# A change to a kernel

A Trainium2 kernel in raw Bass. Each change is traced through the code before it is run; then its result is given, and at the end why.

## The inputs

From the reference program:

~~~python
kernel_name = 'mk_seq_preln_d1_jaxref_r4_bfeaa9'
_drawn_inputs = setup_inputs
def setup_inputs(seed: int=0):
    np.random.seed(seed)
    _w = jnp.asarray
    def _L0_attn_setup():
        import jax, jax.numpy as jnp
        import numpy as np
        from jax import lax
        DIM = 256
        B, N = (4, 1024)
        def _rmsnorm(x, gamma):
            scale = jnp.asarray(x.shape[-1], x.dtype) ** 0.5
            norm = jnp.sqrt(jnp.sum(x * x, axis=-1, keepdims=True))
            return x / jnp.maximum(norm, 1e-12) * scale * gamma
        key = jax.random.key(seed)
        k1, k2 = jax.random.split(key)
        x = jax.random.normal(k1, (B, N, DIM), dtype=jnp.float32)
        w_qkva = jax.random.normal(k2, (3 * DIM, DIM), dtype=jnp.float32) * DIM ** (-0.5)
        gamma = jnp.ones((DIM,), dtype=jnp.float32)
        return {'x': x, 'w_qkva': w_qkva, 'gamma': gamma}
    _L0_attn_in = _L0_attn_setup()
    def _L0_ffn_setup():
        import jax, jax.numpy as jnp
        import numpy as np
        D_MODEL = 256
        HIDDEN = 1024
        NUM_ROUTED = 7
        TOP_K = 2
        def _swiglu(x_flat, wg, wu, wd):
            g = jnp.einsum('nd,edh->enh', x_flat, wg)
            u = jnp.einsum('nd,edh->enh', x_flat, wu)
            h = jax.nn.silu(g) * u
            return jnp.einsum('enh,ehd->end', h, wd)
        key = jax.random.key(seed)
        ks = jax.random.split(key, 8)
        s = 0.02
        return {'x': jax.random.normal(ks[0], (4, 512, D_MODEL), jnp.float32), 'router_w': jax.random.normal(ks[1], (NUM_ROUTED, D_MODEL), jnp.float32) * s, 'w_gate': jax.random.normal(ks[2], (NUM_ROUTED, D_MODEL, HIDDEN), jnp.float32) * s, 'w_up': jax.random.normal(ks[3], (NUM_ROUTED, D_MODEL, HIDDEN), jnp.float32) * s, 'w_down': jax.random.normal(ks[4], (NUM_ROUTED, HIDDEN, D_MODEL), jnp.float32) * s, 'sw_gate': jax.random.normal(ks[5], (1, D_MODEL, HIDDEN), jnp.float32) * s, 'sw_up': jax.random.normal(ks[6], (1, D_MODEL, HIDDEN), jnp.float32) * s, 'sw_down': jax.random.normal(ks[7], (1, HIDDEN, D_MODEL), jnp.float32) * s}
    _L0_ffn_in = _L0_ffn_setup()
    _d = {'L0_attn_x': _L0_attn_in['x'], 'L0_attn_w_qkva': _L0_attn_in['w_qkva'], 'L0_attn_gamma': _L0_attn_in['gamma'], 'L0_ffn_router_w': _L0_ffn_in['router_w'], 'L0_ffn_w_gate': _L0_ffn_in['w_gate'], 'L0_ffn_w_up': _L0_ffn_in['w_up'], 'L0_ffn_w_down': _L0_ffn_in['w_down'], 'L0_ffn_sw_gate': _L0_ffn_in['sw_gate'], 'L0_ffn_sw_up': _L0_ffn_in['sw_up'], 'L0_ffn_sw_down': _L0_ffn_in['sw_down']}
    _x0 = _d['L0_attn_x']
    _d['L0_attn_x'] = jax.random.normal(jax.random.fold_in(jax.random.key(seed), 1), (4, 1024, 256), dtype=_x0.dtype)
    del _x0
    return _d
def setup_inputs(seed=0):
    import zlib
    import numpy as np
    out = dict(_drawn_inputs(seed))
    spreads = {'L0_attn_gamma': (1.0, 0.2)}
    factors = {'L0_ffn_router_w': 4.691,
     'L0_ffn_w_gate': 3.991,
     'L0_ffn_w_up': 3.944,
     'L0_ffn_w_down': 3.948,
     'L0_ffn_sw_gate': 2.85,
     'L0_ffn_sw_up': 2.817,
     'L0_ffn_sw_down': 2.818}
    for name, (base, spread) in spreads.items():
        noise = np.random.default_rng([zlib.crc32(name.encode()), seed]).standard_normal(out[name].shape)
        drawn = base * np.exp(spread * noise) if base else spread * noise
        out[name] = jnp.asarray(drawn.astype(out[name].dtype))
    for name, factor in factors.items():
        out[name] = (out[name] * factor).astype(out[name].dtype)
    return out
~~~

## The kernel

This version passes the check below. Parts that the changes do not touch are left out, as marked.

~~~python
from contextlib import ExitStack
import concourse.bass as bass
from concourse import mybir
F32 = mybir.dt.float32
F32R = mybir.dt.float32r
I32 = mybir.dt.int32
ALU = mybir.AluOpType
ACT = mybir.ActivationFunctionType
AX_X = mybir.AxisListType.X
P = 128
SLOT = 256
EPS = 1e-5
TINY2 = 1e-24
LOWEST = -3.0e38
def preln_scan_moe_kernel(nc, x, w_qkva, gamma, router_w, w_gate, w_up, w_down,
                          sw_gate, sw_up, sw_down, out):
    B, S, D = x.shape
    E, _, H = w_gate.shape
    N = B * S
    TILES = N // P
    BT = S // P
    CH = 512
    CT = CH // P
    KD = D // P
    JH = H // P
    EP = 8
    TOP = 2
    ST = SLOT // P
    SHARED = N // SLOT
    SA = SHARED // 2
    SBN = SHARED - SA
    ROUTED = (TOP * N + E * (SLOT - 1)) // SLOT
    ROUTED += ROUTED % 2
    THR = N // SLOT
    ZEROS = 4
    PAIRS = JH // 2
    WPART = KD * H
# ... lines 38 to 40 left out
    z_dram = nc.dram_tensor("z_rows", [N, D], F32).ap()
    sorted_dram = nc.dram_tensor("sorted_rows", [ROUTED * SLOT, D], F32).ap()
    y_dram = nc.dram_tensor("expert_rows", [ROUTED * SLOT, D], F32).ap()
    BK = 32
    NBK = P // BK
    LD = 16 * NBK
    def piece_of(dram, slot, a):
        v = dram.rearrange("(s b j) (a c) -> s a j b c", b=SLOT // BK, j=BK, a=NBK)
        return v[bass.ds(slot, 1), a].rearrange("s j b c -> (s j) b c")
    def rows_of(dram, slot):
        return dram.rearrange("(s t p) d -> s p t d", p=P, t=ST)[bass.ds(slot, 1)].rearrange(
            "a p t d -> p (a t) d")
    with ExitStack() as ctx:
        base = [(nc.sbuf_base + 31) // 32 * 32]
        def place(name, shape, dtype=F32, at=None):
            free = 4
            for n in shape[1:]:
                free *= n
            if at is None:
                at = base[0]
                base[0] += (free + 31) // 32 * 32
            return nc.alloc_sbuf_tensor_at(name, shape, dtype, offset=at), at
        def sb(name, shape, dtype=F32, at=None):
            return place(name, shape, dtype, at)[0]
        resid = sb("resid", [P, TILES, D])
        raw = sb("raw", [P, 3, WPART])
        w_hi, w_lo, w_at = [], [], []
        for b in range(2):
# ... lines 69 to 71 left out
            w_lo.append(sb(f"w_lo{b}", [P, 3, WPART], F32R))
        h_hi, h_at = place("h_hi", [P, JH, SLOT], F32R)
        h_lo = sb("h_lo", [P, JH, SLOT], F32R)
        xs_hi, xs_at = place("xs_hi", [P, 2, KD, SLOT], F32R)
        xs_lo = sb("xs_lo", [P, 2, KD, SLOT], F32R)
        x_rows, rows_at = place("x_rows", [P, 2, SLOT // BK, KD * BK])
        y_rows = sb("y_rows", [P, 2, ST, D])
        silu = sb("silu", [P, 2, 2, SLOT])
        h32 = sb("h32", [P, 2, 2, SLOT])
        z_all = sb("z_all", [P, TILES, D], at=w_at[1])
        hT_at = w_at[1] + 4 * TILES * D
        hT_hi = sb("hT_hi", [P, 2, KD, CH], F32R, at=hT_at)
        hT_lo = sb("hT_lo", [P, 2, KD, CH], F32R, at=hT_at + 8 * KD * CH)
        a_sb = sb("a_sb", [P, 2, KD, CH], at=h_at)
        y_sb = sb("y_sb", [P, 2, KD, CH], at=h_at + 8 * KD * CH)
        w_nat = sb("w_nat", [P, 3 * KD, D], at=h_at)
        wT_32 = sb("wT_32", [P, KD, 3 * D], at=h_at + 8 * KD * CH)
        wT_hi = sb("wT_hi", [P, KD, 3 * D], F32R, at=rows_at + 8 * ST * D)
        wT_lo = sb("wT_lo", [P, KD, 3 * D], F32R, at=rows_at + 8 * ST * D + 12 * KD * D)
        zT = [sb("zT", [P, KD, CH], at=xs_at)] * (TILES // CT - 3) + [
            sb("zT_5", [P, KD, CH], at=hT_at + 8 * KD * CH), sb("zT_6", [P, KD, CH], at=hT_at),
            sb("zT_7", [P, KD, CH], at=hT_at + 4 * KD * CH)]
        incl = sb("incl", [P, EP, TILES], at=hT_at + 8 * KD * CH)
        cmp = sb("cmp", [P, EP, THR], at=hT_at + 8 * KD * CH + 1024)
        owner_c = sb("owner_c", [1, ROUTED, E], at=hT_at + 8 * KD * CH + 2048)
        GR = 8
        got = sb("got", [P, GR, TOP, D], at=w_at[0])
        ident = sb("ident", [P, P])
        below = sb("below", [P, P])
        ones = sb("ones", [P, P])
        zeros = sb("zeros", [P, D])
        eps = sb("eps", [P, CT])
        power = sb("power", [P, CT])
        r_nat = sb("r_nat", [E, D])
        rT = sb("rT", [P, KD, EP])
        g_nat = sb("g_nat", [KD, P])
        gT = sb("gT", [P, KD])
        stats1 = sb("stats1", [P, CT, 6])
        stats2 = sb("stats2", [P, CT, 6])
        mv1 = sb("mv1", [P, TILES, 2])
        mv2 = sb("mv2", [P, TILES, 2])
        scale1 = sb("scale1", [P, TILES])
        bias1 = sb("bias1", [P, TILES])
        scale2 = sb("scale2", [P, TILES])
        bias2 = sb("bias2", [P, TILES])
        p_var, p_rstd, p_len = (sb(n, [P, CT]) for n in ("p_var", "p_rstd", "p_len"))
        state = sb("state", [P, KD])
        iota_i = sb("iota_i", [P, 64], I32)
        iota_f = sb("iota_f", [P, 64])
        DESC, SLOTS, THRS = iota_f[:, 0:EP], iota_f[0:1, EP:EP + ROUTED], iota_f[:, 48:48 + THR]
        assert EP + ROUTED <= 48 and THR <= 16
        logits = sb("logits", [P, TILES, EP])
        first = sb("first", [P, TOP, TILES, EP])
        tmp = sb("tmp", [P, TILES, EP])
        count = sb("count", [P, EP, TILES])
# ... lines 127 to 139 left out
        ps = ctx.enter_context(nc.psum_tensor("ps", [P, 8, 512], F32))
        def sem(name):
            return ctx.enter_context(nc.semaphore(name))
        NC = N // CH
        x_in = [sem(f"x_in{g}") for g in range(NC)]
        small_in = sem("small_in")
        raw_in = [sem(f"raw_in{k}") for k in range(3)]
        consts = sem("consts")
        pool_step = sem("pool_step")
        dve_step = sem("dve_step")
        warm = sem("warm")
        prep = sem("prep")
        prep_done = sem("prep_done")
        wT_split = sem("wT_split")
        mv1_ready, mv2_ready = sem("mv1_ready"), sem("mv2_ready")
        scaled1 = sem("scaled1")
        h_ready1 = sem("h_ready1")
        hT_psum = sem("hT_psum")
        hT_rounded = sem("hT_rounded")
        hT_split = sem("hT_split")
        a_psum, kv_psum, q_psum = sem("a_psum"), sem("kv_psum"), sem("q_psum")
        a_ready = sem("a_ready")
        y_ready = sem("y_ready")
        o_ready = sem("o_ready")
# ... lines 164 to 188 left out
        gated = sem("gated")
        hhi_ready = sem("hhi_ready")
        h_ready = sem("h_ready")
        down_psum = sem("down_psum")
        down_free = sem("down_free")
        y_out = [sem("y_out0"), sem("y_out1")]
        got_in = [sem(f"got_in{k}") for k in range(GR)]
        mixed = sem("mixed")
        outs = sem("outs")
        POOL_LO = (0, 2)
        NB0 = SA + ROUTED
        def place_of(j, p):
            return j * ST + (p % ST + p // ST * (TILES // 2))
        block = ctx.enter_context(nc.Block())
        def raw_rows(gate, up, down):
            return (gate.rearrange("(p k) h -> p k h", p=P), up.rearrange("(p k) h -> p k h", p=P),
                    down.rearrange("(j p) d -> p j d", p=P))
        raw_v = [raw[:, 0, :].rearrange("p (k h) -> p k h", k=KD),
                 raw[:, 1, :].rearrange("p (k h) -> p k h", k=KD),
                 raw[:, 2, :].rearrange("p (j d) -> p j d", j=JH)]
        @block.sync
        def _(sp):
            for g in range(NC):
                sp.dma_start(resid[:, g * CT:(g + 1) * CT, :], x_t[:, g * CT:(g + 1) * CT, :]
                             ).then_inc(x_in[g], 16)
                if g == 0:
                    sp.wait_ge(small_in, 48)
            def load_x(n, slot, dram, par, at):
                sp.wait_ge(xT_psum, n + 1)
                for a in range(NBK):
                    sp.dma_start(x_rows[a * BK:(a + 1) * BK, par, :, :], piece_of(dram, slot, a)
                                 ).then_inc(x_ld[par], 16)
# ... lines 221 to 223 left out
            def store_z(g):
                sp.wait_ge(z_ready, g + 1)
                sp.dma_start(z_v[g], z_all[:, g * CT:(g + 1) * CT, :]).then_inc(z_out[g], 16)
            sp.wait_ge(zeros_made, 1)
            rows = sorted_dram.rearrange("(z k p) d -> z p k d", p=P, z=ZEROS)
# ... lines 229 to 237 left out
            def load_w(sources, m):
                for k, src in enumerate(sources):
                    sp.wait_ge(wlo_ready[k], m)
                    sp.dma_start(raw_v[k], src).then_inc(raw_in[k], 16)
            def load_expert(r, m):
                e = sp.value_load(owner[0:1, bass.ds(r, 1)], min_val=0, max_val=E - 1)
                def of(w):
                    return w[bass.ds(e, 1)].rearrange("a r c -> (a r) c")
                load_w(raw_rows(of(w_gate), of(w_up), of(w_down)), m)
# ... lines 247 to 267 left out
            def store(j):
                sp.wait_ge(mixed, j * (2 * TOP * ST) + 2 * TOP * ST)
                for half in range(2):
                    if half:
                        sp.wait_ge(down_free, j + (NB0 + 2))
                    t0 = j * ST + half * (TILES // 2)
                    sp.dma_start(out_t[:, bass.ds(t0, ST), :], resid[:, bass.ds(t0, ST), :]
                                 ).then_inc(outs, 16)
# ... lines 276 to 286 left out
        def _(pool):
            made = [0]
            def own(ins):
                made[0] += 1
                ins.then_inc(pool_step, 1)
            def step(ins):
                own(ins)
                pool.wait_ge(pool_step, made[0])
            own(pool.memset(ident[:, :], 0.0))
            own(pool.memset(below[:, :], 1.0))
            own(pool.memset(ones[:, :], 1.0))
            own(pool.memset(eps[:, :], EPS))
            own(pool.memset(power[:, :], -0.5))
            own(pool.iota(iota_i[:, 0:EP], pattern=[[-1, EP]], base=EP, channel_multiplier=0))
            own(pool.iota(iota_i[:, EP:48], pattern=[[1, 48 - EP]], base=0, channel_multiplier=0))
            own(pool.iota(iota_i[:, 48:64], pattern=[[SLOT, 16]], base=0, channel_multiplier=0))
            pool.wait_ge(pool_step, made[0])
            pool.affine_select(out=ident[:, :], in_=ident[:, :], compare_op=ALU.not_equal, fill=1.0,
                               base=0, pattern=[[-1, P]], channel_multiplier=1).then_inc(consts, 1)
            pool.affine_select(out=below[:, :], in_=below[:, :], compare_op=ALU.is_gt, fill=0.0,
                               base=0, pattern=[[1, P]], channel_multiplier=-1).then_inc(consts, 1)
            pool.tensor_copy(iota_f[:, :], iota_i[:, :]).then_inc(consts, 1)
            def inv_sqrt(out, a):
                step(pool.tensor_tensor(out, a, power[:, :], ALU.pow))
            def scales1(g):
                ts = slice(g * CT, (g + 1) * CT)
                pool.wait_ge(mv1_ready, g + 1)
                var, mean = mv1[:, ts, 1], mv1[:, ts, 0]
                step(pool.tensor_tensor(p_var[:, :], var, eps[:, :], ALU.add))
                inv_sqrt(p_rstd[:, :], p_var[:, :])
                step(pool.tensor_tensor(p_len[:, :], var, p_rstd[:, :], ALU.mult))
                step(pool.tensor_tensor(p_len[:, :], p_len[:, :], p_rstd[:, :], ALU.mult))
                step(pool.tensor_scalar(p_len[:, :], p_len[:, :], float(D), TINY2, ALU.mult, ALU.max))
                inv_sqrt(p_var[:, :], p_len[:, :])
                step(pool.tensor_tensor(p_var[:, :], p_var[:, :], p_rstd[:, :], ALU.mult))
                step(pool.tensor_scalar(scale1[:, ts], p_var[:, :], float(D) ** 0.5, None, ALU.mult))
                step(pool.tensor_tensor(p_len[:, :], mean, scale1[:, ts], ALU.mult))
                pool.tensor_scalar(bias1[:, ts], p_len[:, :], -1.0, None, ALU.mult
                                   ).then_inc(scaled1, 1)
                pool.wait_ge(scaled1, g + 1)
            def scales2(g):
                ts = slice(g * CT, (g + 1) * CT)
                pool.wait_ge(mv2_ready, g + 1)
                step(pool.tensor_tensor(p_var[:, :], mv2[:, ts, 1], eps[:, :], ALU.add))
                inv_sqrt(scale2[:, ts], p_var[:, :])
                step(pool.tensor_tensor(p_len[:, :], mv2[:, ts, 0], scale2[:, ts], ALU.mult))
                pool.tensor_scalar(bias2[:, ts], p_len[:, :], -1.0, None, ALU.mult
                                   ).then_inc(scaled2, 1)
                pool.wait_ge(scaled2, g + 1)
            def split_lo(k, m, buf):
                pool.wait_ge(whi_ready[k], m + 1)
                pool.tensor_tensor(w_lo[buf][:, k, :], raw[:, k, :], w_hi[buf][:, k, :].bitcast(F32),
                                   ALU.subtract).then_inc(wlo_ready[k], 1)
            pool.wait_ge(pool_step, made[0])
            for g in range(4):
# ... lines 342 to 353 left out
            for t in range(TILES):
                for k in range(TOP):
                    pool.indirect_dma_start(
                        sorted_dram, bass.IndirectOffsetOnAxis(ap=pos[:, k, t:t + 1], axis=0),
                        z_all[:, t, :], None, bounds_check=ROUTED * SLOT - 1).then_inc(scat, 16)
            for k in POOL_LO:
                split_lo(k, 1, 1)
# ... lines 361 to 366 left out
            for i in range(TILES // GR):
                for r in range(GR):
                    t = place_of(i * 2 + r // (2 * ST), r % (2 * ST))
                    if i:
                        j = (i - 1) * 2 + r // (2 * ST)
                        pool.wait_ge(mixed, 2 * TOP * ST * j + 2 * ST + r % (2 * ST) + 1)
                    for k in range(TOP):
                        pool.indirect_dma_start(
                            got[:, r, k, :], None, y_dram,
                            bass.IndirectOffsetOnAxis(ap=pos[:, k, t:t + 1], axis=0),
                            bounds_check=ROUTED * SLOT - 1).then_inc(got_in[r], 16)
        @block.scalar
        def _(act):
            for k, (dst, src) in enumerate((
                    (w_nat[:, :, :], w_qkva.rearrange("(e p) d -> p e d", p=P)),
                    (g_nat[:, :], gamma.rearrange("(k p) -> k p", p=P)),
                    (r_nat[:, :], router_w))):
                act.dma_start(dst, src).then_inc(small_in, 16)
            def h_rows(g):
                act.wait_ge(scaled1, g + 1)
                for t in range(g * CT, (g + 1) * CT):
                    last = act.activation(z_all[:, t, :], resid[:, t, :], ACT.Identity,
                                          scale=scale1[:, t:t + 1], bias=bias1[:, t:t + 1])
                last.then_inc(h_ready1, 1)
            act.wait_ge(consts, 3)
            act.activation(gT[:, :], ones[:, 0:KD], ACT.Sigmoid).then_inc(warm, 1)
            h_rows(0)
            act.wait_ge(prep, 1)
            act.wait_ge(warm, 1)
            act.activation(gT[:, :], ps[:, 6, 0:KD], ACT.Copy).then_inc(prep_done, 1)
            act.activation(rT[:, :, 0:E], ps[:, 7, 0:KD * E].rearrange("p (k e) -> p k e", k=KD),
                           ACT.Copy).then_inc(prep_done, 1)
            act.wait_ge(prep_done, 1)
            for k in range(KD):
                act.activation(wT_32[:, k, :].rearrange("p (a n) -> p a n", a=2),
                               ps[:, 2 * k:2 * k + 2, 0:3 * P], ACT.Copy,
                               scale=gT[:, k:k + 1]).then_inc(prep_done, 1)
            act.wait_ge(prep_done, 2 + KD)
            act.activation(wT_hi[:, :, :], wT_32[:, :, :], ACT.Copy).then_inc(prep_done, 1)
            def x_hi(n, par):
                act.wait_ge(xT_psum, n + 3)
                act.activation(xs_hi[:, par, :, :], ps[:, 6, :].rearrange("p (k n) -> p k n", k=KD),
                               ACT.Copy).then_inc(xhi_ready, 1)
            def z_rows(g):
                act.wait_ge(scaled2, g + 1)
                for t in range(g * CT, (g + 1) * CT):
                    last = act.activation(z_all[:, t, :], resid[:, t, :], ACT.Identity,
                                          scale=scale2[:, t:t + 1], bias=bias2[:, t:t + 1])
                last.then_inc(z_ready, 1)
            def h_hi_part(g):
                act.wait_ge(hT_psum, g + 1)
                if g >= 2:
                    act.wait_ge(q_psum, g - 1)
                act.activation(hT_hi[:, g % 2, :, :], ps[:, 0:2, :], ACT.Copy
                               ).then_inc(hT_rounded, 1)
            def zT_copy(g, bank):
                act.wait_ge(zT_psum, g + 1)
                if g >= 1:
                    act.wait_ge(lg_psum, g)
                act.activation(zT[g][:, :, :], ps[:, bank:bank + 2, :], ACT.Copy).then_inc(zT_ready, 1)
            h_hi_part(0)
            h_rows(1)
            for g in range(NC):
# ... lines 430 to 432 left out
                at = 2 + 2 * (g % 2)
                act.activation(a_sb[:, g % 2, :, :], ps[:, at:at + 2, :], ACT.Sigmoid
                               ).then_inc(a_ready, 1)
                if g + 2 < NC:
# ... lines 437 to 449 left out
            zT_copy(NC - 2, 4)
            def slot(n, u, r=None, m=None, load=None, last=False, between=()):
                for p in range(PAIRS):
                    q = n * PAIRS + p
# ... lines 454 to 466 left out
                if m is not None:
                    act.wait_ge(raw_in[2], load)
                    act.activation(w_hi[u][:, 2, :], raw[:, 2, :], ACT.Copy).then_inc(whi_ready[2], 1)
                if r is not None:
                    act.wait_ge(down_psum, n + 2)
# ... lines 472 to 478 left out
            act.wait_ge(gap_ready, 1)
            act.activation(mix_w[:, 0, :], gap[:, :], ACT.Sigmoid).then_inc(mix_ready, 1)
            act.activation(mix_w[:, 1, :], gap[:, :], ACT.Sigmoid, scale=-1.0).then_inc(mix_ready, 1)
            with act.Fori(1, SA // 2 - 1) as i:
                for u in range(2):
# ... lines 484 to 491 left out
            with act.Fori(0, SBN // 2 - 1) as i:
                for u in range(2):
                    slot(i * 2 + (NB0 + u), u)
            slot(NB0 + SBN - 2, 0)
            slot(NB0 + SBN - 1, 1, last=True)
        @block.tensor
        def _(pe):
            pe.wait_ge(consts, 3)
            pe.wait_ge(small_in, 48)
            pe.transpose(ps[:, 6, 0:KD], g_nat[:, :], ident[0:KD, 0:KD])
            for k in range(KD):
                pe.transpose(ps[:, 7, k * E:k * E + E], r_nat[:, k * P:(k + 1) * P], ident[0:E, 0:E])
            for k in range(KD):
                for e in range(3 * KD):
                    last = pe.transpose(ps[:, 2 * k + e // 3, (e % 3) * P:(e % 3 + 1) * P],
                                        w_nat[:, e, k * P:(k + 1) * P], ident[:, :])
            last.then_inc(prep, 1)
            pe.wait_ge(prep_done, 2 + KD)
            def turn(g, bank, signal):
                for kd in range(KD):
                    for k in range(CT):
                        last = pe.transpose(ps[:, bank + kd, k * P:(k + 1) * P],
                                            z_all[:, g * CT + k, kd * P:(kd + 1) * P], ident[:, :])
                last.then_inc(signal, 1)
            def turn_h(g):
                pe.wait_ge(h_ready1, g + 1)
                if g >= 1:
                    pe.wait_ge(hT_split, g)
                if g >= 4:
                    pe.wait_ge(lg_ready, g - 3)
                turn(g, 0, hT_psum)
            def turn_z(g, bank):
                pe.wait_ge(z_ready, g + 1)
                if g >= 1:
                    pe.wait_ge(lg_ready, g)
                turn(g, bank, zT_psum)
            def route(g, bank):
                pe.wait_ge(zT_ready, g + 1)
                if g >= 1:
                    pe.wait_ge(lg_ready, g)
                for k in range(CT):
                    for kd in range(KD):
                        last = pe.matmul(ps[:, bank, k * EP:k * EP + E],
                                         zT[g][:, kd, k * P:(k + 1) * P], rT[:, kd, 0:E],
                                         start=kd == 0, stop=kd == KD - 1)
                last.then_inc(lg_psum, 1)
            def project(g, part, bank, signal):
                c = g % 2
                for e in range(KD):
                    at = (part * KD + e) * P
                    terms = [(w, h, kd) for kd in range(KD)
                             for w, h in ((wT_hi, hT_hi), (wT_hi, hT_lo), (wT_lo, hT_hi))]
                    for i, (w, h, kd) in enumerate(terms):
                        last = pe.matmul(ps[:, bank + e, :], w[:, kd, at:at + P], h[:, c, kd, :],
                                         start=i == 0, stop=i == len(terms) - 1)
                last.then_inc(signal, 1)
            def turn_back(g, bank):
                pe.wait_ge(o_ready, g + 1)
                if g >= 1:
                    pe.wait_ge(res_ready, g)
                for k in range(CT):
                    for e in range(KD):
                        at = (k % 2) * D + e * P
                        last = pe.transpose(ps[:, bank + k // 2, at:at + P],
                                            y_sb[:, g % 2, e, k * P:(k + 1) * P], ident[:, :])
                last.then_inc(o_psum, 1)
            turn_h(0)
            pe.wait_ge(wT_split, 1)
            for g in range(NC):
                one = 2 + 2 * (g % 2)
                two = 6 - one
                pe.wait_ge(hT_split, g + 1)
                if g >= 1:
                    pe.wait_ge(y_ready, g)
                project(g, 2, one, a_psum)
                if g >= 1:
                    turn_back(g - 1, 6)
                if g >= 3:
                    route(g - 3, 0)
                if g >= 1:
                    pe.wait_ge(o_ready, g)
                project(g, 1, two, kv_psum)
                if g + 1 < NC:
                    turn_h(g + 1)
                pe.wait_ge(a_ready, g + 1)
                project(g, 0, one, q_psum)
                if g >= 2:
                    pe.wait_ge(hT_split, min(g + 2, NC))
                    turn_z(g - 2, 0)
            route(NC - 3, 0)
            turn_back(NC - 1, 2)
            turn_z(NC - 2, 4)
            pe.wait_ge(lg_ready, NC - 2)
            def last_route():
                pe.wait_ge(res_ready, NC)
                route(NC - 2, 7)
            def last_turn():
                pe.wait_ge(zT_ready, NC - 1)
                turn_z(NC - 1, 4)
            def ranks():
                pe.wait_ge(hot, 1)
                flat = tmp[:, :, :].rearrange("p t e -> p (t e)")
                pe.matmul(ps[:, 7, 0:TILES * EP], below[:, :], flat, start=True, stop=True)
                pe.matmul(ps[:, 7, TILES * EP:2 * TILES * EP], ones[:, :], flat, start=True, stop=True
                          ).then_inc(pre_psum, 1)
            def slot(n, u, buf, m=None, between=()):
                pe.wait_ge(x_split, n + 1)
                if m is not None:
# ... lines 600 to 602 left out
                for p in range(PAIRS):
                    q = n * PAIRS + p
                    pe.wait_ge(gated, q + 1)
                    for j in (2 * p, 2 * p + 1):
                        for part in range(2):
# ... lines 608 to 611 left out
                            for i, (w, xx, kd) in enumerate(terms):
                                last = pe.matmul(o, w[:, part, at[kd]:at[kd] + P], xx[:, u, kd, :],
                                                 start=i == 0, stop=i == len(terms) - 1)
                    last.then_inc(gu_psum, 1)
                    if p in between:
                        between[p]()
# ... lines 618 to 622 left out
                for p in range(PAIRS):
                    pe.wait_ge(h_ready, n * PAIRS + (p + 3))
                    for j in (2 * p, 2 * p + 1):
                        for t in range(ST):
                            terms = ((h_hi, hi), (h_hi, lo), (h_lo, hi))
                            for i, (hh, w) in enumerate(terms):
                                last = pe.matmul(ps[:, 4 + t, 0:D], hh[:, j, t * P:(t + 1) * P],
                                                 w[:, 2, j * D:(j + 1) * D],
                                                 start=j == 0 and i == 0,
                                                 stop=j == JH - 1 and i == len(terms) - 1)
                last.then_inc(down_psum, 1)
            for k in range(3):
                pe.wait_ge(wlo_ready[k], 1)
# ... lines 636 to 649 left out
        def _(dve):
# ... lines 651 to 653 left out
            def step(ins):
                made[0] += 1
                ins.then_inc(dve_step, 1)
                dve.wait_ge(dve_step, made[0])
# ... lines 658 to 660 left out
            step(dve.memset(keep[:, :, 0:1], 0.0))
            def statistics(g, stats, mv, signal):
                if g >= 1:
                    dve.wait_ge(signal, g)
                for k in range(CT):
                    last = dve.bn_stats(stats[:, k, :], resid[:, g * CT + k, :])
                step(last)
                for k in range(CT):
                    last = dve.bn_aggr(mv[:, g * CT + k, :], stats[:, k, :])
                last.then_inc(signal, 1)
            def statistics1(g):
                dve.wait_ge(x_in[g], 16)
                statistics(g, stats1, mv1, mv1_ready)
            def h_lo_part(g):
                dve.wait_ge(hT_rounded, g + 1)
                dve.tensor_tensor(hT_lo[:, g % 2, :, :], ps[:, 0:2, :],
                                  hT_hi[:, g % 2, :, :].bitcast(F32), ALU.subtract
                                  ).then_inc(hT_split, 1)
            def residual(g, bank=6):
                dve.wait_ge(o_psum, g + 1)
                rows = resid[:, g * CT:(g + 1) * CT, :]
                dve.tensor_tensor(rows, ps[:, bank:bank + 2, :].rearrange("p b (k d) -> p (b k) d", d=D), rows,
                                  ALU.add).then_inc(res_ready, 1)
                dve.wait_ge(res_ready, g + 1)
                statistics(g, stats2, mv2, mv2_ready)
            def take_logits(g, bank):
                dve.wait_ge(lg_psum, g + 1)
                dve.tensor_copy(logits[:, g * CT:(g + 1) * CT, 0:E],
                                ps[:, bank, 0:CT * EP].rearrange("p (k e) -> p k e", e=EP)[:, :, 0:E]
                                ).then_inc(lg_ready, 1)
            def scan(g):
# ... lines 692 to 696 left out
                for e in range(KD):
                    last = dve.tensor_tensor_scan(y_sb[:, c, e, :], a_sb[:, c, e, :], ps[:, kv + e, :],
                                                  state[:, e:e + 1] if c else 0.0, ALU.mult, ALU.add)
                last.then_inc(y_ready, 1)
                dve.wait_ge(y_ready, g + 1)
                if c == 0:
                    step(dve.tensor_copy(state[:, :], y_sb[:, c, :, CH - 1]))
            def times_q(g):
                c, q = g % 2, 2 + 2 * (g % 2)
                dve.wait_ge(q_psum, g + 1)
                dve.tensor_tensor(y_sb[:, c, :, :], ps[:, q:q + 2, :], y_sb[:, c, :, :], ALU.mult
                                  ).then_inc(o_ready, 1)
            def turn_x(n, par, nth):
                dve.wait_ge(x_ld[par], nth)
                for k in range(KD):
                    last = dve.transpose(ps[:, 6, k * SLOT:(k + 1) * SLOT].rearrange("p (b j) -> p b j", j=BK),
                                         x_rows[:, par, :, :].rearrange("p b (i k) -> p k b i", k=KD)[:, k])
                last.then_inc(xT_psum, 1)
            def x_lo(n, par):
                dve.wait_ge(xhi_ready, n + 1)
                dve.tensor_tensor(xs_lo[:, par, :, :], ps[:, 6, :].rearrange("p (k n) -> p k n", k=KD),
                                  xs_hi[:, par, :, :].bitcast(F32), ALU.subtract).then_inc(x_split, 1)
            statistics1(0)
            statistics1(1)
            dve.wait_ge(prep_done, 3 + KD)
            dve.tensor_tensor(wT_lo[:, :, :], wT_32[:, :, :], wT_hi[:, :, :].bitcast(F32), ALU.subtract
                              ).then_inc(wT_split, 1)
            h_lo_part(0)
            dve.wait_ge(wT_split, 1)
            for g in range(2, 4):
                statistics1(g)
            for g in range(NC):
                if g >= 1:
                    residual(g - 1)
                if g >= 3:
                    take_logits(g - 3, 0)
                scan(g)
                if g + 1 < NC:
                    h_lo_part(g + 1)
                else:
                    turn_x(0, 0, LD)
                    x_lo(0, 0)
# ... lines 739 to 743 left out
            def over_experts(a):
                return a.unsqueeze(2).broadcast_to([P, TILES, EP])
# ... lines 746 to 765 left out
            def rank():
# ... lines 767 to 800 left out
                dve.tensor_copy(owner[:, :], owner_f[:, :]).then_inc(routed, 1)
            def mix(j, u, nth):
                for k in range(TOP):
                    for p in range(2 * ST):
                        r = u * 2 * ST + p
                        if k == 0:
                            dve.wait_ge(got_in[r], nth)
                        else:
                            dve.wait_ge(mixed, j * (2 * TOP * ST) + (p + 1))
                        t = place_of(j, p)
                        row = resid[:, bass.ds(t, 1), :]
                        dve.scalar_tensor_tensor(out=row, in0=got[:, r, k:k + 1, :],
                                                 scalar=mix_w[:, k, bass.ds(t, 1)], in1=row,
                                                 op0=ALU.mult, op1=ALU.add).then_inc(mixed, 1)
            def split_hi(k, m, buf, load):
                dve.wait_ge(raw_in[k], load)
                dve.tensor_copy(w_hi[buf][:, k, :], raw[:, k, :]).then_inc(whi_ready[k], 1)
            def split_lo(k, m, buf, half):
                cols = slice(half * WPART // 2, (half + 1) * WPART // 2)
                dve.wait_ge(whi_ready[k], m + 1)
                ins = dve.tensor_tensor(w_lo[buf][:, k, cols], raw[:, k, cols],
                                        w_hi[buf][:, k, cols].bitcast(F32), ALU.subtract)
                if half:
                    ins.then_inc(wlo_ready[k], 1)
            def slot(n, u, nth, m=None, load=None, shared=None, back=None, between=()):
                for p in range(PAIRS):
                    q = n * PAIRS + p
# ... lines 828 to 830 left out
                    dve.tensor_tensor(h32[:, par, :, :], ps[:, 2 * par:2 * par + 2, SLOT:2 * SLOT],
                                      silu[:, par, :, :], ALU.mult).then_inc(gated, 1)
                    if m is not None and p < 2:
                        dve.wait_ge(gu_psum, n * PAIRS)
# ... lines 835 to 852 left out
                if shared is not None:
                    dve.wait_ge(down_psum, n + 2)
                    if back is not None:
                        dve.wait_ge(mixed, back * (4 * TOP * ST) + 2 * TOP * ST * (u + 1))
                    rows = resid[:, bass.ds(shared, ST), :]
                    dve.tensor_tensor(rows, ps[:, 4:6, 0:D], rows, ALU.add).then_inc(down_free, 1)
                    dve.wait_ge(down_free, n + 2)
            def choices():
                take_logits(NC - 1, 7)
                for k in range(TOP):
                    choose(k)
# ... lines 864 to 886 left out
_INS = ['L0_attn_x', 'L0_attn_w_qkva', 'L0_attn_gamma', 'L0_ffn_router_w', 'L0_ffn_w_gate',
        'L0_ffn_w_up', 'L0_ffn_w_down', 'L0_ffn_sw_gate', 'L0_ffn_sw_up', 'L0_ffn_sw_down']
def kernel(**inputs):
# ... lines 890 to 895 left out
    for name in _INS:
        a = _np.ascontiguousarray(inputs[name])
        arrays[f"in_{name}_dram"] = a
        args.append(nc.dram_tensor(f"in_{name}_dram", a.shape, _mybir.dt.from_np(a.dtype), kind="ExternalInput").ap())
    shape = inputs['L0_attn_x'].shape
    args.append(nc.dram_tensor("out_0_dram", shape, _mybir.dt.float32, kind="ExternalOutput").ap())
# ... lines 902 to 905 left out
~~~

## The check

Each version is built for the chip and then run in the instruction-level simulator with its race detector on. The run must end, and the outputs must be finite and agree with the reference within bounds. A version can fail by a data race, a semaphore race, a deadlock, NaN or inf, wrong values, a read of memory that it has not written, or a refusal by the build. The simulator fills memory that was never written with NaN and refuses most reads of bytes that still belong to an earlier tile.

## Change 1, to the kernel above

~~~diff
--- before.py
+++ after.py
@@ -85,9 +85,9 @@
         a_sb = sb("a_sb", [P, 2, KD, CH], at=h_at)
         y_sb = sb("y_sb", [P, 2, KD, CH], at=h_at + 8 * KD * CH)
         w_nat = sb("w_nat", [P, 3 * KD, D], at=h_at)
-        wT_32 = sb("wT_32", [P, KD, 3 * D], at=h_at + 8 * KD * CH)
-        wT_hi = sb("wT_hi", [P, KD, 3 * D], F32R, at=rows_at + 8 * ST * D)
-        wT_lo = sb("wT_lo", [P, KD, 3 * D], F32R, at=rows_at + 8 * ST * D + 12 * KD * D)
+        wT_32 = sb("wT_32", [P, 3, KD, D], at=h_at + 8 * KD * CH)
+        wT_hi = sb("wT_hi", [P, 3, KD, D], F32R, at=rows_at + 8 * ST * D)
+        wT_lo = sb("wT_lo", [P, 3, KD, D], F32R, at=rows_at + 8 * ST * D + 12 * KD * D)
         zT = [sb("zT", [P, KD, CH], at=xs_at)] * (TILES // CT - 3) + [
             sb("zT_5", [P, KD, CH], at=hT_at + 8 * KD * CH), sb("zT_6", [P, KD, CH], at=hT_at),
             sb("zT_7", [P, KD, CH], at=hT_at + 4 * KD * CH)]
@@ -106,15 +106,17 @@
         rT = sb("rT", [P, KD, EP])
         g_nat = sb("g_nat", [KD, P])
         gT = sb("gT", [P, KD])
+        warmed = sb("warmed", [P, 1])
         stats1 = sb("stats1", [P, CT, 6])
         stats2 = sb("stats2", [P, CT, 6])
         mv1 = sb("mv1", [P, TILES, 2])
         mv2 = sb("mv2", [P, TILES, 2])
+        var1 = sb("var1", [P, TILES])
         scale1 = sb("scale1", [P, TILES])
         bias1 = sb("bias1", [P, TILES])
         scale2 = sb("scale2", [P, TILES])
         bias2 = sb("bias2", [P, TILES])
-        p_var, p_rstd, p_len = (sb(n, [P, CT]) for n in ("p_var", "p_rstd", "p_len"))
+        p_var, p_len = (sb(n, [P, CT]) for n in ("p_var", "p_len"))
         state = sb("state", [P, KD])
         iota_i = sb("iota_i", [P, 64], I32)
         iota_f = sb("iota_f", [P, 64])
@@ -147,10 +149,12 @@
         consts = sem("consts")
         pool_step = sem("pool_step")
         dve_step = sem("dve_step")
-        warm = sem("warm")
         prep = sem("prep")
         prep_done = sem("prep_done")
+        wT_made = sem("wT_made")
+        wT_rounded = sem("wT_rounded")
         wT_split = sem("wT_split")
+        mv1_taken = sem("mv1_taken")
         mv1_ready, mv2_ready = sem("mv1_ready"), sem("mv2_ready")
         scaled1 = sem("scaled1")
         h_ready1 = sem("h_ready1")
@@ -195,6 +199,8 @@
         got_in = [sem(f"got_in{k}") for k in range(GR)]
         mixed = sem("mixed")
         outs = sem("outs")
+        PARTS = (2, 1, 0)
+        PART_BANKS = (0, 1, 6)
         POOL_LO = (0, 2)
         NB0 = SA + ROUTED
         def place_of(j, p):
@@ -311,16 +317,8 @@
             def scales1(g):
                 ts = slice(g * CT, (g + 1) * CT)
                 pool.wait_ge(mv1_ready, g + 1)
-                var, mean = mv1[:, ts, 1], mv1[:, ts, 0]
-                step(pool.tensor_tensor(p_var[:, :], var, eps[:, :], ALU.add))
-                inv_sqrt(p_rstd[:, :], p_var[:, :])
-                step(pool.tensor_tensor(p_len[:, :], var, p_rstd[:, :], ALU.mult))
-                step(pool.tensor_tensor(p_len[:, :], p_len[:, :], p_rstd[:, :], ALU.mult))
-                step(pool.tensor_scalar(p_len[:, :], p_len[:, :], float(D), TINY2, ALU.mult, ALU.max))
-                inv_sqrt(p_var[:, :], p_len[:, :])
-                step(pool.tensor_tensor(p_var[:, :], p_var[:, :], p_rstd[:, :], ALU.mult))
-                step(pool.tensor_scalar(scale1[:, ts], p_var[:, :], float(D) ** 0.5, None, ALU.mult))
-                step(pool.tensor_tensor(p_len[:, :], mean, scale1[:, ts], ALU.mult))
+                inv_sqrt(scale1[:, ts], var1[:, ts])
+                step(pool.tensor_tensor(p_len[:, :], mv1[:, ts, 0], scale1[:, ts], ALU.mult))
                 pool.tensor_scalar(bias1[:, ts], p_len[:, :], -1.0, None, ALU.mult
                                    ).then_inc(scaled1, 1)
                 pool.wait_ge(scaled1, g + 1)
@@ -389,20 +387,8 @@
                                           scale=scale1[:, t:t + 1], bias=bias1[:, t:t + 1])
                 last.then_inc(h_ready1, 1)
             act.wait_ge(consts, 3)
-            act.activation(gT[:, :], ones[:, 0:KD], ACT.Sigmoid).then_inc(warm, 1)
+            act.activation(warmed[:, :], ones[:, 0:1], ACT.Sigmoid)
             h_rows(0)
-            act.wait_ge(prep, 1)
-            act.wait_ge(warm, 1)
-            act.activation(gT[:, :], ps[:, 6, 0:KD], ACT.Copy).then_inc(prep_done, 1)
-            act.activation(rT[:, :, 0:E], ps[:, 7, 0:KD * E].rearrange("p (k e) -> p k e", k=KD),
-                           ACT.Copy).then_inc(prep_done, 1)
-            act.wait_ge(prep_done, 1)
-            for k in range(KD):
-                act.activation(wT_32[:, k, :].rearrange("p (a n) -> p a n", a=2),
-                               ps[:, 2 * k:2 * k + 2, 0:3 * P], ACT.Copy,
-                               scale=gT[:, k:k + 1]).then_inc(prep_done, 1)
-            act.wait_ge(prep_done, 2 + KD)
-            act.activation(wT_hi[:, :, :], wT_32[:, :, :], ACT.Copy).then_inc(prep_done, 1)
             def x_hi(n, par):
                 act.wait_ge(xT_psum, n + 3)
                 act.activation(xs_hi[:, par, :, :], ps[:, 6, :].rearrange("p (k n) -> p k n", k=KD),
@@ -417,7 +403,8 @@
                 act.wait_ge(hT_psum, g + 1)
                 if g >= 2:
                     act.wait_ge(q_psum, g - 1)
-                act.activation(hT_hi[:, g % 2, :, :], ps[:, 0:2, :], ACT.Copy
+                bank = 0 if g else 4
+                act.activation(hT_hi[:, g % 2, :, :], ps[:, bank:bank + 2, :], ACT.Copy
                                ).then_inc(hT_rounded, 1)
             def zT_copy(g, bank):
                 act.wait_ge(zT_psum, g + 1)
@@ -498,15 +485,17 @@
         def _(pe):
             pe.wait_ge(consts, 3)
             pe.wait_ge(small_in, 48)
-            pe.transpose(ps[:, 6, 0:KD], g_nat[:, :], ident[0:KD, 0:KD])
+            pe.transpose(ps[:, 7, 0:KD], g_nat[:, :], ident[0:KD, 0:KD])
             for k in range(KD):
-                pe.transpose(ps[:, 7, k * E:k * E + E], r_nat[:, k * P:(k + 1) * P], ident[0:E, 0:E])
-            for k in range(KD):
-                for e in range(3 * KD):
-                    last = pe.transpose(ps[:, 2 * k + e // 3, (e % 3) * P:(e % 3 + 1) * P],
-                                        w_nat[:, e, k * P:(k + 1) * P], ident[:, :])
+                last = pe.transpose(ps[:, 7, KD + k * E:KD + k * E + E], r_nat[:, k * P:(k + 1) * P],
+                                    ident[0:E, 0:E])
             last.then_inc(prep, 1)
-            pe.wait_ge(prep_done, 2 + KD)
+            for part, bank in zip(PARTS, PART_BANKS):
+                for k in range(KD):
+                    for e in range(KD):
+                        last = pe.transpose(ps[:, bank, k * D + e * P:k * D + (e + 1) * P],
+                                            w_nat[:, part * KD + e, k * P:(k + 1) * P], ident[:, :])
+                last.then_inc(prep, 1)
             def turn(g, bank, signal):
                 for kd in range(KD):
                     for k in range(CT):
@@ -519,7 +508,7 @@
                     pe.wait_ge(hT_split, g)
                 if g >= 4:
                     pe.wait_ge(lg_ready, g - 3)
-                turn(g, 0, hT_psum)
+                turn(g, 0 if g else 4, hT_psum)
             def turn_z(g, bank):
                 pe.wait_ge(z_ready, g + 1)
                 if g >= 1:
@@ -538,11 +527,11 @@
             def project(g, part, bank, signal):
                 c = g % 2
                 for e in range(KD):
-                    at = (part * KD + e) * P
+                    at = e * P
                     terms = [(w, h, kd) for kd in range(KD)
                              for w, h in ((wT_hi, hT_hi), (wT_hi, hT_lo), (wT_lo, hT_hi))]
                     for i, (w, h, kd) in enumerate(terms):
-                        last = pe.matmul(ps[:, bank + e, :], w[:, kd, at:at + P], h[:, c, kd, :],
+                        last = pe.matmul(ps[:, bank + e, :], w[:, part, kd, at:at + P], h[:, c, kd, :],
                                          start=i == 0, stop=i == len(terms) - 1)
                 last.then_inc(signal, 1)
             def turn_back(g, bank):
@@ -556,13 +545,14 @@
                                             y_sb[:, g % 2, e, k * P:(k + 1) * P], ident[:, :])
                 last.then_inc(o_psum, 1)
             turn_h(0)
-            pe.wait_ge(wT_split, 1)
             for g in range(NC):
                 one = 2 + 2 * (g % 2)
                 two = 6 - one
                 pe.wait_ge(hT_split, g + 1)
                 if g >= 1:
                     pe.wait_ge(y_ready, g)
+                if g == 0:
+                    pe.wait_ge(wT_split, 1)
                 project(g, 2, one, a_psum)
                 if g >= 1:
                     turn_back(g - 1, 6)
@@ -570,10 +560,14 @@
                     route(g - 3, 0)
                 if g >= 1:
                     pe.wait_ge(o_ready, g)
+                if g == 0:
+                    pe.wait_ge(wT_split, 2)
                 project(g, 1, two, kv_psum)
                 if g + 1 < NC:
                     turn_h(g + 1)
                 pe.wait_ge(a_ready, g + 1)
+                if g == 0:
+                    pe.wait_ge(wT_split, 3)
                 project(g, 0, one, q_psum)
                 if g >= 2:
                     pe.wait_ge(hT_split, min(g + 2, NC))
@@ -668,12 +662,18 @@
                 for k in range(CT):
                     last = dve.bn_aggr(mv[:, g * CT + k, :], stats[:, k, :])
                 last.then_inc(signal, 1)
+                dve.wait_ge(signal, g + 1)
             def statistics1(g):
                 dve.wait_ge(x_in[g], 16)
-                statistics(g, stats1, mv1, mv1_ready)
+                statistics(g, stats1, mv1, mv1_taken)
+                ts = slice(g * CT, (g + 1) * CT)
+                step(dve.tensor_scalar(var1[:, ts], mv1[:, ts, 1], EPS, TINY2 / D, ALU.add, ALU.mult))
+                dve.tensor_tensor(var1[:, ts], var1[:, ts], mv1[:, ts, 1], ALU.max
+                                  ).then_inc(mv1_ready, 1)
             def h_lo_part(g):
                 dve.wait_ge(hT_rounded, g + 1)
-                dve.tensor_tensor(hT_lo[:, g % 2, :, :], ps[:, 0:2, :],
+                bank = 0 if g else 4
+                dve.tensor_tensor(hT_lo[:, g % 2, :, :], ps[:, bank:bank + 2, :],
                                   hT_hi[:, g % 2, :, :].bitcast(F32), ALU.subtract
                                   ).then_inc(hT_split, 1)
             def residual(g, bank=6):
@@ -716,13 +716,27 @@
                 dve.wait_ge(xhi_ready, n + 1)
                 dve.tensor_tensor(xs_lo[:, par, :, :], ps[:, 6, :].rearrange("p (k n) -> p k n", k=KD),
                                   xs_hi[:, par, :, :].bitcast(F32), ALU.subtract).then_inc(x_split, 1)
+            def prepare(nth, part):
+                dve.wait_ge(prep, nth + 2)
+                dve.tensor_tensor(wT_32[:, part, :, :], ps[:, PART_BANKS[nth], :].rearrange("p (k n) -> p k n", k=KD),
+                                  gT[:, :].unsqueeze(2).broadcast_to([P, KD, D]), ALU.mult
+                                  ).then_inc(wT_made, 1)
+                dve.wait_ge(wT_made, nth + 1)
+                dve.tensor_copy(wT_hi[:, part, :, :], wT_32[:, part, :, :]).then_inc(wT_rounded, 1)
+                dve.wait_ge(wT_rounded, nth + 1)
+                dve.tensor_tensor(wT_lo[:, part, :, :], wT_32[:, part, :, :],
+                                  wT_hi[:, part, :, :].bitcast(F32), ALU.subtract).then_inc(wT_split, 1)
             statistics1(0)
+            dve.wait_ge(prep, 1)
+            dve.tensor_copy(gT[:, :], ps[:, 7, 0:KD])
+            dve.tensor_copy(rT[:, :, 0:E], ps[:, 7, KD:KD + KD * E].rearrange("p (k e) -> p k e", k=KD)
+                            ).then_inc(prep_done, 1)
+            dve.wait_ge(prep_done, 1)
+            prepare(0, PARTS[0])
+            prepare(1, PARTS[1])
             statistics1(1)
-            dve.wait_ge(prep_done, 3 + KD)
-            dve.tensor_tensor(wT_lo[:, :, :], wT_32[:, :, :], wT_hi[:, :, :].bitcast(F32), ALU.subtract
-                              ).then_inc(wT_split, 1)
             h_lo_part(0)
-            dve.wait_ge(wT_split, 1)
+            prepare(2, PARTS[2])
             for g in range(2, 4):
                 statistics1(g)
             for g in range(NC):
~~~

### Trace

1. Hunks, in order.
 - `wT_32`, `wT_hi`, `wT_lo`: shape `[P, KD, 3*D]` becomes `[P, 3, KD, D]` at the same offsets.
 - New `warmed` and `var1`; `p_rstd` is gone.
 - Semaphore `warm` is gone; `wT_made`, `wT_rounded`, `mv1_taken` are new; constants `PARTS`, `PART_BANKS` are new.
 - Pool `scales1`: shortened, reads `var1`.
 - ACT: preparation of `gT`, `rT`, `wT_32`, `wT_hi` removed; `h_hi_part(0)` reads banks 4-5.
 - PE: small transposes go to bank 7, weights to banks 0, 1, 6; `turn_h(0)` goes to banks 4-5; the `prep_done` wait is removed; `wT_split` waits 1, 2, 3 are added; `project` is re-indexed.
 - DVE: `statistics` waits on its own signal, `statistics1` makes `var1`, `prepare` is new, and the order of early work changes.

2. Sizes. D = 256, KD = 2, CT = 4, TILES = 32. `wT_32` was 2·768·4 = 6144 B and is now 3·2·256·4 = 6144 B; the offset `12 * KD * D` = 6144 still puts `wT_lo` directly behind `wT_hi`. Growth: `warmed` 32 B, `var1` 128 B, `p_rstd` minus 32 B, so +128 B. Lines 127 to 139 hold unseen allocations, so no total can be formed. Semaphores rise by two; the printed ones are far below 256.

3. Weight layout. For part `p`, the transpose of `w_nat[:, part*KD+e, k*P:(k+1)*P]` lands at column `k*D + e*P`: 0, 128, 256, 384, which fill one bank of 512. The view `"p (k n) -> p k n"` gives `wT_32[:, part, k, e*P + n]`. `project` reads `w[:, part, kd, e*P:e*P+P]`. The old column was `(part*KD+e)*P` with the same kd, so the values correspond. The scale `gT[:, :].unsqueeze(2).broadcast_to([P, KD, D])` gives each partition its gamma for chunk k, as the old `scale=gT[:, k:k+1]` did.

4. Operand legality. `prepare`'s first `tensor_tensor` has one PSUM input and one SBUF input; the Trainium skill allows VectorE at most one tensor input from PSUM. The rest are SBUF operands starting at partition 0. Writing F32R by `tensor_copy` and by a subtract matches the forms in `split_hi` and `split_lo`.

5. Is `gT` complete when `prepare(0)` reads it? Its copy carries no increment; the following `rT` copy increments `prep_done`, and `dve.wait_ge(prep_done, 1)` follows. One instruction intervenes on a strict-FIFO queue, and that later instruction's completion is waited for. The Trainium skill states that a stale same-engine read is removed by a semaphore or by one intervening DVE op; both are here.

6. `rT` for PE: `route` reads it from g = 3. PE has by then passed `wT_split` 1, which DVE raises only after its own `prep_done` wait. The chain is complete.

7. PE against DVE on the preparation banks. PE writes bank 7 and raises `prep` to 1, then bank 0 (2), bank 1 (3), bank 6 (4). DVE reads bank 7 at 1 while PE may write 0, 1, 6; `prepare(nth)` waits `nth + 2`, so 2, 3, 4 match banks 0, 1, 6. No bank is written and read together.

8. Reuse of those banks. `turn_h(0)` writes 4-5, untouched before. `project(0, 2, 2)` writes 2-3, also fresh. `project(0, 1, 4)` overwrites 4-5: PE has passed `hT_split` 1, raised by `h_lo_part(0)`, which itself waited for ACT's `hT_rounded`; both readers are done. `turn_h(1)` writes 0-1 after PE passed `wT_split` 2, so `prepare(0)` and `prepare(1)` have read them. Bank 6 is next written by `turn_back(0, 6)` at g = 1, after `wT_split` 3 at g = 0. Bank 7 is used by `route` only much later. For g ≥ 1, all of `turn_h`, `h_hi_part`, `h_lo_part` agree on bank 0, as before.

9. Aliases in SBUF. `a_sb` covers `w_nat`: its first write follows `a_psum`, raised by a matmul after all `w_nat` transposes on PE, whose MATMULs complete in program order. `y_sb` covers `wT_32`: can `scan(0)` overwrite part 0 (the first 2048 B) while the last `prepare(2)` subtract still reads it? The old `dve.wait_ge(wT_split, 1)` is gone. Between them DVE runs `statistics1(2)` and `statistics1(3)`, with waits on `dve_step` and `mv1_taken` of later instructions in the same FIFO, so the read is finished. `wT_hi`/`wT_lo` occupy `y_rows`, `silu`, `h32` exactly as before, and those are written after the projections.

10. Inside `prepare`: the scaled write is waited by `wT_made` nth+1, the rounding by `wT_rounded` nth+1, then the subtract raises `wT_split`. Counts reach 1, 2, 3, each from DVE alone. PE's waits 1 (part 2), 2 (part 1), 3 (part 0) match `PARTS`.

11. Statistics. At g = 0 `bn_aggr` raises `mv1_taken` to 1, waited; the step writes `var1`, waited; the max raises `mv1_ready` to 1. Pool waits g + 1 and reads `var1` and the mean, both complete. At g = 3 the numbers are 4 and 4. `mv2_ready` is only additionally waited by its own engine after its increment, so no stall arises.

12. Arithmetic. Old scale: √D·r / √max(D·var·r², TINY2), with r = (var+EPS)^-0.5. This equals 1/√max(var, (var+EPS)·TINY2/D). The new code computes exactly that: `ALU.add` EPS, `ALU.mult` TINY2/D ≈ 3.9e-27, max with var, power -0.5. About 4e-32 at var near 0 is still a normal fp32. `power` is `[P, CT]`, matching `var1[:, ts]`.

13. Deadlock. DVE: `statistics1(0)` needs only x; `prep` 1 to 3 needs PE, which waits only for `consts` and `small_in`. PE then waits `h_ready1` 1 from ACT, which needs `scaled1` 1 and hence `mv1_ready` 1, already raised. DVE waits `hT_rounded` 1 from ACT after `hT_psum` 1: available. ACT's `h_rows(1)` needs `mv1_ready` 2, raised before `h_lo_part(0)`. `prepare(2)` needs `prep` 4, raised before `turn_h(0)`. PE's wait for `wT_split` 3 precedes no signal that `prepare(2)` needs. No cycle appears.

14. Removed ACT block: `warm` and the `prep_done` waits went together in the printed lines. `warmed` is written by ACT and read by nobody; its `ones` input is ordered by `consts` 3. Parts of `scan` and Pool lines 342 to 353 are unseen.

15. Weighing: no fault was found. The riskiest new access is `turn_h(1)` into banks 0-1 after `prepare`, closed by `pe.wait_ge(wT_split, 2)`; next is `scan(0)` over `wT_32`, closed by the waits in `statistics1(2)`. The forecast is a pass.

Verdict before the run: it passes the check (chance of passing: 88 in 100).

### Result

The version passed the check.

## Why change 1 passed

A near version failed with a data race:

~~~text
PsumBankConflict: PSUM bank conflict (core 0): PE WRITE(ps) and the earlier DVE READ(ps) both use PSUM bank 0, partitions 0-31, and nothing orders them: the earlier instruction is DVE instruction #34 and engine PE is only synchronized with DVE instructions through #33.
Prior Instruction I-4127 : DVE TensorTensor wait:S[prep]>=4 out=[dt.float32@wT_32_69_set:[[1536, 128], [1, 512]]] in=[dt.float32@ps_set:[[4096, 128], [1, 512]], dt.float32@gT_89_set:[[2, 128], [1, 2], [0, 256]]] op=AluOpType.mult  update:S[wT_made]++1
[cut]
~~~

From that version to this one:

~~~diff
--- before.py
+++ after.py
@@ -201,4 +201,5 @@
         outs = sem("outs")
         PARTS = (2, 1, 0)
+        PART_BANKS = (0, 1, 6)
         POOL_LO = (0, 2)
         NB0 = SA + ROUTED
@@ -490,8 +491,8 @@
                                     ident[0:E, 0:E])
             last.then_inc(prep, 1)
-            for part in PARTS:
+            for part, bank in zip(PARTS, PART_BANKS):
                 for k in range(KD):
                     for e in range(KD):
-                        last = pe.transpose(ps[:, part, k * D + e * P:k * D + (e + 1) * P],
+                        last = pe.transpose(ps[:, bank, k * D + e * P:k * D + (e + 1) * P],
                                             w_nat[:, part * KD + e, k * P:(k + 1) * P], ident[:, :])
                 last.then_inc(prep, 1)
@@ -718,5 +719,5 @@
             def prepare(nth, part):
                 dve.wait_ge(prep, nth + 2)
-                dve.tensor_tensor(wT_32[:, part, :, :], ps[:, part, :].rearrange("p (k n) -> p k n", k=KD),
+                dve.tensor_tensor(wT_32[:, part, :, :], ps[:, PART_BANKS[nth], :].rearrange("p (k n) -> p k n", k=KD),
                                   gT[:, :].unsqueeze(2).broadcast_to([P, KD, D]), ALU.mult
                                   ).then_inc(wT_made, 1)
~~~

The weak place is PE's reuse of banks 0-1 by `turn_h(1)`, which comes after `pe.wait_ge(wT_split, 2)` and before `pe.wait_ge(wT_split, 3)`. Only the first two `prepare` calls are then known to be finished. `PART_BANKS = (0, 1, 6)` makes exactly those two read banks 0 and 1. The third reads bank 6, whose next PE write is `turn_back(0, 6)` at g = 1, after the wait for 3.

The near version used the part number as the bank, so with `PARTS = (2, 1, 0)` the third call, `prepare(2, 0)`, read bank 0. The message names that read: a DVE TensorTensor waiting `S[prep]>=4` and incrementing `wT_made`, DVE instruction #34, while PE is synchronized only through #33. The PE instruction is cut off; it is likely a transpose of `turn_h(1)`, the first PE write to bank 0 after the weight transposes.

The rule comes from the message and the PSUM page of the Trainium skill: two engines may not touch one bank and quadrant unordered. Before the change `pe.wait_ge(prep_done, 2 + KD)` held PE until ACT had evacuated the weight banks. The simulator pass does not settle a chip run (not run).

The trace in hindsight. The forecast was right. Step 8 decided it: it pairs "`turn_h(1)` writes 0-1 after PE passed `wT_split` 2" with `prepare(0)` and `prepare(1)`, and bank 6 with `wT_split` 3, which is the ordering the near version lacked. Step 7 counted `prep` 2, 3, 4 for banks 0, 1, 6 correctly. One sentence of step 8 misleads, without harm to the forecast: "Bank 7 is used by `route` only much later" overlooks `turn_back(0, 6)`, which writes `ps[:, bank + k // 2, at:at + P]` and so reaches bank 7 as well as bank 6 at g = 1. That write comes after PE has passed `wT_split` 1, which DVE raises only after its two reads of bank 7, so the reuse is ordered. Step 14 left `scan` and part of the Pool block unseen, and step 2 could not total the space; the pass settles both doubts for this check.

To carry over. When one wait for a whole PSUM evacuation is split into counted waits, list for each bank which count covers its last read and compare that with the next write to the bank in the other engine's program order.
